# A change to a kernel

A Trainium2 kernel in raw Bass. Each change is traced through the code before it is run; then its result is given, and at the end why.

## The inputs

From the reference program:

~~~python
kernel_name = 'mk_adaln_d1_jaxref_r8_f4a0f6'
~~~

The reference program's inputs, by name, type and shape:

~~~text
L0_attn_x: float32 [2, 1024, 256]
L0_attn_Wq: float32 [256, 2048]
L0_attn_bq: float32 [2048]
L0_attn_Wk: float32 [256, 2048]
L0_attn_bk: float32 [2048]
L0_attn_Wv: float32 [256, 2048]
L0_attn_bv: float32 [2048]
L0_attn_Wo: float32 [2048, 256]
L0_attn_bo: float32 [256]
L0_ffn_wq_gate: int32 [704, 256]
L0_ffn_s_gate: float32 [704]
L0_ffn_wq_up: int32 [704, 256]
L0_ffn_s_up: float32 [704]
L0_ffn_wq_down: int32 [256, 704]
L0_ffn_s_down: float32 [256]
L0_c: float32 [2, 256]
L0_wmod: float32 [256, 1536]
~~~

## The kernel

This version passes the check below. Parts that the changes do not touch are left out, as marked.

~~~python
from contextlib import ExitStack
import numpy as np
import concourse.bass as bass
from concourse import mybir
F32 = mybir.dt.float32
F32R = mybir.dt.float32r
BF16 = mybir.dt.bfloat16
I32 = mybir.dt.int32
ALU = mybir.AluOpType
ACT = mybir.ActivationFunctionType
AX = mybir.AxisListType.X
P = 128
BATCH, SEQ, DIM = 2, 1024, 256
HEADS, DH = 16, 128
# ... lines 15 to 17 left out
KT = DIM // P
NQ = SEQ // P
NTT = TOK // P
CH = 512
NCH = TOK // CH
HM = (HID + P - 1) // P
HLAST = HID - (HM - 1) * P
FULL = HM - 1
PAIRS = HEADS // 2
UNITS = 2 * BATCH
# ... lines 28 to 30 left out
SCALE = DH ** -0.5
# ... lines 32 to 34 left out
COL_BQ, COL_BK, COL_BV = 0, HEADS, 2 * HEADS
COL_C = 3 * HEADS
COL_SG = COL_C + BATCH * KT
COL_SU = COL_SG + HM
COL_SD = COL_SU + HM
NCOLS = COL_SD + KT
SROWS = NCOLS - COL_SG
MOD_SA, MOD_CA, MOD_SB, MOD_CB, MOD_GA, MOD_GB = (KT * j for j in range(6))
LATE_PAIRS = [(which, p) for p in range(HM // 2) for which in range(2)]
DOWN_PAIRS = HM // 2
GU = 8
# ... lines 46 to 63 left out
T_GROUPS = [0 if s in SIDE_STEPS else (t + 4) // 4 for s, t in enumerate(ORDER)]
T_UNIT = sum(T_GROUPS)
def first_group(u, step):
    here = T_GROUPS if u != ALL_UNITS - 1 else [(t + 4) // 4 for t in ORDER]
    return sum(here[:step])
# ... lines 69 to 107 stand in the diff
        make:W10- turn:3.1 turn:4.0 make:W11- scores:6 make:D1 turn:5.0 scores:7 make:D2 turn:5.1""",
    SCALAR_PLAN: """out:K0+ exp:7- turn:6.0- exp:0 out:Q0+ turn:7.0- turn:7.1- high:P0- turn:0.0 exp:1 exp:2
        high:P1- turn:1.0 turn:1.1 exp:3 turn:2.0 exp:4 gated:0 out:D0 turn:3.0
        exp:5 turn:3.1 turn:4.0 out:D1 exp:6 turn:5.0 out:D2 turn:5.1""",
    VECTOR_PLAN: """largest:3 max:0 turn:6.0- turn:7.0- turn:7.1- max:1 low:P0- max:2 turn:0.0 moments:0
        low:P1- max:3 sum:W00- turn:1.0 width:X max:4 turn:1.1 turn:2.0 sum:W01- max:5 turn:3.0 sum:W10- turn:3.1 turn:4.0
        sum:W11- max:6 max:7 turn:5.0 turn:5.1"""}
ENDING = {
    TENSOR_PLAN: """turn:6.0- turn:7.0- turn:7.1- make:P0- make:P1- xn2:0 xn2:1 make:W00- make:W01- make:W10- make:W11-
        xn2:2 xn2:3 ffn:0 ffn:1 ffn:2 ffn:3 ffn:4 ffn:5""",
    SCALAR_PLAN: """exp:7- turn:6.0- turn:7.0- turn:7.1- silu_table:0 high:P0- normal:0 normal:1 normal:2 normal:3
        normal:4 normal:5 normal:6 normal:7 high:P1- h2out:0 h2out:1 h2out:2 silu:0 h2out:3 silu:1 gu:0 silu:2 gu:1 silu:3 gu:2
# ... lines 120 to 128 stand in the diff
    plan = last.get(u, {}).get(plan, plan)
    for token in plan.split():
        what, name = token.rstrip("+-").split(":")
        v = u + {"+": 1, "-": -1}.get(token[-1], 0)
        if what == "split":
            which = "QKVO".index(name)
            n = v // UNITS + (which != WO)
            if v % UNITS == (0 if which == WO else 2) and n < PAIRS and v < ALL_UNITS:
                out.append((what, which, n))
        elif name[0] in "LDXB":
            kind = {"L": "late", "D": "down", "X": "width", "B": "bias"}[name[0]]
            out.append((what, v, (kind, int(name[1:] or 0))))
        elif what in ("float", "largest", "moments", "newton", "normal", "ffn", "silu", "gu", "xn", "xout", "xlow",
                      "gates", "bias", "gated", "xn2", "h2out", "silu_table", "mods"):
            out.append((what, v, (int(name),)))
        elif name[0] in "KQ":
# ... lines 145 to 148 left out
        elif what in ("side", "back"):
# ... lines 150 to 165 left out
FIRST_QK = [("qk", 0, 1, 0), ("qk", 0, 0, 0), ("qk", 0, 1, 1), ("qk", 0, 0, 1)]
FIRST_V = [("v", 0, 0), ("v", 0, 1)]
BEFORE_LOOP = FIRST_QK + FIRST_V + [piece for what, _, piece in unit_plan(TENSOR_PLAN, 0) if what == "make"]
PIECES = FIRST_QK + FIRST_V + [piece for u in range(ALL_UNITS + 1) for what, _, piece in unit_plan(TENSOR_PLAN, u)
                               if what == "make"]
PIECE_AT = {piece: n for n, piece in enumerate(PIECES)}
RANK = {piece: sum(other[0] == piece[0] for other in PIECES[:n]) for piece, n in PIECE_AT.items()}
PER_PASS = {"qk": 4 * UNITS, "v": 2 * UNITS, "pv": 2 * UNITS, "wo": 4 * UNITS, "gate": 0, "bias": 0, "late": 0, "down": 0, "width": 0}
PIECES_PER_PASS = sum(PER_PASS.values())
class Span:
# ... lines 176 to 180 left out
    def count(self, n, per_round):
        return n if self.i is None else self.i * per_round + (n - per_round)
    def pieces(self, piece):
        return self.count(PIECE_AT[piece] + 1, PIECES_PER_PASS)
    def rank(self, piece, more=0):
        return self.count(RANK[piece] + more, PER_PASS[piece[0]])
    def bank(self, piece):
        return PIECE_AT[piece] % 2
    def before(self, piece):
        n = PIECE_AT[piece]
        return PIECES[n - 2] if n >= 2 else None
    def tiles(self, u, step):
        return self.count(u * NQ + step, TILES)
    def passes(self, n):
# ... lines 195 to 200 stand in the diff
        return self.count((u + 1) * each, UNITS * each)
def unit_batch(u):
    return u // 2 % BATCH
def build(nc, x, wq, bq, wk, bk, wv, bv, wo, bo, wq_gate, s_gate, wq_up, s_up, wq_down, s_down, c, wmod,
          cos, sin, out):
    with ExitStack() as ctx:
        def sem(name):
            return ctx.enter_context(nc.semaphore(name))
        base = (nc.sbuf_base + 31) // 32 * 32
        KB = 1024
        A_HTH, A_HTL, A_Y = 0, 16 * KB, 32 * KB
        A_QK, A_V, A_PT = 48 * KB, 80 * KB, 112 * KB
        A_W, A_ROPE, A_RAW, A_P, A_SMALL = 148 * KB, 172 * KB, 188 * KB, 194 * KB, 194 * KB + 512 * P_BLOCKS
# ... lines 214 to 216 left out
        def at(name, offset, shape, dt):
            return nc.alloc_sbuf_tensor_at(name, shape, dt, offset=base + offset)
# ... lines 219 to 221 left out
            small_at[0] += (size + 31) // 32 * 32
            return t
        hT_hi = at("hT_hi", A_HTH, [P, KT, TOK], F32R)
        hT_lo = at("hT_lo", A_HTL, [P, KT, TOK], F32R)
# ... lines 226 to 231 stand in the diff
        pT_lo = at("pT_lo", A_PT + 18 * KB, [P, NQ + 1, CH], F32R)
        w_hi = at("w_hi", A_W, [P, 3, KT, 2 * DH], F32R)
        w_lo = at("w_lo", A_W + 6 * KB, [P, 3, KT, 2 * DH], F32R)
        wo_hi = at("wo_hi", A_WO, [P, 2, DIM], F32R)
        wo_lo = at("wo_lo", A_WO + 2 * KB, [P, 2, DIM], F32R)
        o_hi = at("o_hi", A_O, [P, 2, CH], F32R)
        o_lo = at("o_lo", A_O + 4 * KB, [P, 2, CH], F32R)
        cos_sb = at("cos_sb", A_ROPE, [P, SEQ], F32)
        sin_sb = at("sin_sb", A_ROPE + 4 * KB, [P, SEQ], F32)
        straight = at("straight", A_ROPE + 8 * KB, [P, 2, CH], F32)
        swapped = at("swapped", A_ROPE + 12 * KB, [P, 2, CH], F32)
# ... lines 243 to 250 left out
        cols = small("cols", [P, NCOLS], F32)
        bq_s = small("bq_s", [P, HEADS], F32)
# ... lines 253 to 310 left out
        largest = small("largest", [P, 7], F32)
# ... lines 312 to 318 left out
        ps_r = ctx.enter_context(nc.psum_tensor("ps_r", [P, 2, CH], F32))
# ... lines 320 to 330 left out
        raw_ready = [sem(f"raw_{x}_ready") for x in ("wq", "wk", "wv", "wo")]
# ... lines 332 to 337 left out
        mod_ready = sem("mod_ready")
# ... lines 339 to 349 left out
        w_hi_ready = [sem(f"{x}_hi_ready") for x in ("wq", "wk", "wv", "wo")]
        w_ready = [sem(f"{x}_ready") for x in ("wq", "wk", "wv", "wo")]
        scores_ready = sem("scores_ready")
        max_ready = sem("max_ready")
        exp_ready = sem("exp_ready")
# ... lines 355 to 360 stand in the diff
        side_hi_ready = {t: sem(f"side_hi_ready{t}") for t in SIDE}
        side_ready = {t: sem(f"side_ready{t}") for t in SIDE}
        piece_made = sem("piece_made")
        y_added = sem("y_added")
        straight_ready = sem("straight_ready")
        swapped_ready = [sem(f"swapped_ready{n}") for n in range(2)]
        first_swapped = [sem(f"first_swapped{n}") for n in range(4)]
        rotated = sem("rotated")
        qk_sum = sem("qk_sum")
        qk_hi_ready = sem("qk_hi_ready")
        qk_ready = sem("qk_ready")
# ... lines 372 to 416 left out
        w_buffers = [(w_raw[:, j, :, :], w_hi[:, j, :, :], w_lo[:, j, :, :]) for j in range(3)]
# ... lines 418 to 428 left out
        def rope_buffers(piece):
            return (straight_b, swapped_b) if piece in FIRST_QK[2:] else (straight, swapped)
# ... lines 431 to 454 left out
        def _(sp):
            def load_w(j, n):
# ... lines 457 to 460 left out
                sp.dma_start(w_buffers[j][0], src).then_inc(raw_ready[j], 16)
            def load_x(n):
                sp.dma_start(x_in[:, 4 * n:4 * n + 4, :], x_t[:, 4 * n:4 * n + 4, :]).then_inc(x_ready[n], 16)
            def load_mod(j, part, done):
                sp.dma_start(wmod_a[:, :, j, :], wmod_t[:, :, part, :]).then_inc(done, 16)
            sp.dma_start(c_rows[:, :], c.rearrange("b (k p) -> (b k) p", p=P)).then_inc(c_ready, 16)
# ... lines 467 to 477 left out
            sp.dma_start(cos_sb[:, :], cos).then_inc(tables_ready, 16)
            sp.dma_start(sin_sb[:, :], sin).then_inc(tables_ready, 16)
# ... lines 480 to 482 left out
            for j, part in enumerate((2, 5)):
                sp.dma_start(wmod_g[:, :, j, :], wmod_t[:, :, part, :]).then_inc(wmod_b_ready, 16)
            sp.wait_ge(zeroed, 1)
            for src, r0 in ((s_gate, 0), (s_up, HM)):
                sp.dma_start(s_rows[r0:r0 + HM - 1, :], src[0:(HM - 1) * P].rearrange("(m p) -> m p", p=P))\
                    .then_inc(s_rows_ready, 16)
                sp.dma_start(s_rows[r0 + HM - 1:r0 + HM, 0:HLAST],
                             src[(HM - 1) * P:HID].rearrange("(a p) -> a p", a=1)).then_inc(s_rows_ready, 16)
            sp.dma_start(s_rows[2 * HM:SROWS, :], s_down.rearrange("(k p) -> k p", p=P)).then_inc(s_rows_ready, 16)
            def swap_halves(ps, piece):
# ... lines 493 to 498 stand in the diff
                        .then_inc(first_swapped[RANK[piece]] if piece in FIRST_QK else swapped_ready[q], 16)
            def move_squares(ps, u, step):
                t = ORDER[step]
                sp.wait_ge(squares_ready, ps.sides(u, step, 1))
                sp.dma_start(side_out[SIDE.index(t)], squares[:, 0:(t + 1) * P]).then_inc(side_written[t], 16)
            def move_back(ps, u, step):
                t = ORDER[step]
                sp.wait_ge(side_written[t], ps.units_done(u, 16))
                dst = side_p[SIDE_SLOT[t]][:, 0:(t + 1) * P].rearrange("p (i f) -> p i f", i=P // SQUARE)
                src = side_out[SIDE.index(t)].rearrange("(i p) (j f) -> j p i f", p=SQUARE, j=P // SQUARE)
                for j in range(P // SQUARE):
                    sp.dma_start(dst[j * SQUARE:j * SQUARE + SQUARE, :, :], src[j]).then_inc(side_landed[t], 16)
            def run(ps):
                for u in ps.units:
# ... lines 513 to 520 left out
                    if n < PAIRS and u % UNITS == 1:
                        for j, shared in ((WK, WK), (WQ, WQ), (WV, WO)):
                            sp.wait_ge(w_ready[shared], ps.passes(n))
                            load_w(j, ps.passes(n))
                    if n < PAIRS and u % UNITS == 2:
                        sp.wait_ge(w_ready[WV], ps.passes(n + 1))
# ... lines 527 to 531 left out
            sp.dma_start(wo_all[:, :, :], wo_t).then_inc(wo_all_ready, 16)
            sp.wait_ge(w_ready[WV], 1)
# ... lines 534 to 537 left out
            sp.wait_ge(piece_made, PIECE_AT[("qk", ALL_UNITS - 3, 0, 1)] + 1)
            for n, src in enumerate((wq_gate, wq_up)):
                sp.dma_start(int_main[n][:, :, :], src[0:4 * P, :].rearrange("(m p) d -> p m d", p=P))\
                    .then_inc(ints_ready[n], 16)
                sp.dma_start(int_rest[:, n, 0, :], src[4 * P:5 * P, :]).then_inc(ints_ready[2], 16)
                sp.dma_start(int_rest[0:HLAST, n, 1, :], src[5 * P:HID, :]).then_inc(ints_ready[2], 16)
            run(Span(ALL_UNITS - 3, ALL_UNITS - 2))
            for j in range(4):
                sp.wait_ge(w_ready[j], PAIRS)
            down_src = wq_down.rearrange("(k p) h -> p k h", p=P)
            sp.dma_start(int_down[:, :, 0:HID], down_src).then_inc(ints_ready[3], 16)
            sp.dma_start(int_down[:, :, HID:HM * P], down_src[:, :, FULL * P:HID]).then_inc(ints_ready[3], 16)
            run(Span(ALL_UNITS - 2, ALL_UNITS - 1))
            def load_x2(n):
                sp.dma_start(x2[:, 4 * n:4 * n + 4, :], x_t[:, 4 * n:4 * n + 4, :]).then_inc(x2_in_ready[n], 16)
            sp.wait_ge(scores_ready, (ALL_UNITS - 1) * NQ)
            load_x2(0)
            load_x2(1)
            sp.wait_ge(scores_ready, ALL_UNITS * NQ)
            load_x2(2)
            load_x2(3)
            for first, size in OUT_TILES:
                sp.wait_ge(out_ready, first + size)
                sp.dma_start(out_t[:, first:first + size, :], y[:, first:first + size, :]).then_inc(stored, 16)
            sp.wait_ge(stored, 16 * len(OUT_TILES))
        @block.gpsimd
        def _(pool):
            pool.memset(s_rows[:, :], 0.0).then_inc(zeroed, 1)
            pool.memset(largest[:, :], 0.0).then_inc(largest_cleared, 1)
# ... lines 567 to 570 left out
                               pattern=[[-1, P]], channel_multiplier=1).then_inc(consts_ready, 1)
            pool.affine_select(out=mask_wide[:, SEQ - P:SEQ], in_=mask_wide[:, SEQ - P:SEQ], compare_op=ALU.is_ge,
                               fill=MASKED, base=0, pattern=[[-1, P]], channel_multiplier=1).then_inc(mask_ready, 1)
            def w_low(j, n):
                raw, hi, lo = w_buffers[j]
# ... lines 576 to 594 stand in the diff
                    pool.wait_ge(hT_ready, GROUPS4)
                pool.wait_ge(side_hi_ready[t], ps.units_done(u))
                pool.tensor_tensor(turned_at(t, 0, t + 1)(pT_lo).rearrange("p k (i c) -> p k i c", c=SQUARE), from_squares(side_p[SIDE_SLOT[t]], t)[:, t::-1, :, :],
# ... lines 598 to 604 stand in the diff
                buf = rope_buffers(piece)[1][:, n % 2, :]
                pool.wait_ge(first_swapped[n], 32)
                pool.tensor_tensor(buf, buf, sin_sb[:, piece[3] * CH:piece[3] * CH + CH], ALU.mult).then_inc(rotated, 1)
            def run(ps):
                for what, x, piece in ps.work(POOL_PLAN):
                    if what == "rotate":
                        rotate(ps, piece)
                    elif what == "low":
                        qk_low(ps, piece)
                    elif what == "side":
# ... lines 615 to 628 left out
            def add_rows(n, chain):
# ... lines 630 to 632 left out
                pool.tensor_tensor(x2[part], x2[part], y[part], ALU.add).then_inc(x2_ready, 1)
            def gate_wo():
                hi, lo = wo_hi[:, 1, :], wo_lo[:, 1, :]
                pool.wait_ge(piece_made, PIECE_AT[("wo", ALL_UNITS - 3, 1, 1)] + 1)
                pool.tensor_tensor(gated[:, :], hi.bitcast(F32), lo.bitcast(F32), ALU.add).then_inc(pool_chain, 1)
                pool.wait_ge(pool_chain, 5)
                pool.tensor_tensor(gated[:, :], gated[:, :], g_row[0][:, 1, :], ALU.mult).then_inc(gated_ready, 1)
            def gate_wo_low():
                pool.wait_ge(gated_hi_ready, 1)
                pool.tensor_tensor(wo_lo[:, 1, :], gated[:, :], wo_hi[:, 1, :].bitcast(F32), ALU.subtract).then_inc(wo_gated, 1)
# ... lines 643 to 658 left out
            def h2_low(n):
                pool.wait_ge(h2_hi_ready, n + 1)
                part = (slice(None), n % KT, slice(n // KT * CH, n // KT * CH + CH))
                pool.tensor_tensor(hT_lo[part], h2_at(n), hT_hi[part].bitcast(F32), ALU.subtract).then_inc(h2_ready, 1)
# ... lines 663 to 676 left out
            for n in range(NCH * HM - 2):
# ... lines 678 to 683 left out
                low = gu_lo[:, n % GU, :]
                if size == HLAST:
                    low = gu_hi[HLAST:P, n % GU, :]
                    pool.wait_ge(gu_split, n)
                pool.tensor_tensor(low, gu_at(n, size), gu_hi[0:size, n % GU, :].bitcast(F32), ALU.subtract)\
                    .then_inc(gu_split, 1)
                if size == HLAST:
                    pool.wait_ge(gu_split, n + 1)
        @block.scalar
# ... lines 693 to 710 stand in the diff
                                     ps_r[:, ps.bank(piece), :].rearrange("p (b n) -> p b n", b=BATCH), ACT.Copy)\
                    .then_inc(g_ready, 1)
            def qk_high(ps, piece):
# ... lines 714 to 720 stand in the diff
                nc.scalar.activation(v_hi[:, pb % BATCH, 2 * j:2 * j + 2, :],
                                     ps_r[:, ps.bank(piece), :].rearrange("p (t n) -> p t n", t=2),
                                     ACT.Copy).then_inc(v_hi_ready, 1)
            def o_high(ps, piece):
                act.wait_ge(piece_made, ps.pieces(piece))
                nc.scalar.activation(o_hi[:, piece[2], :], ps_r[:, ps.bank(piece), :], ACT.Copy).then_inc(o_hi_ready, 1)
            def col_out(first, size, n, src):
                act.wait_ge(cols_turned, n)
                nc.scalar.activation(cols[:, first:first + size], src[:, 0:size], ACT.Copy).then_inc(cols_ready, 1)
            def mod_out(n, src):
                first, last = ((MOD_SA, MOD_SB), (MOD_SB, MOD_GB + KT))[n]
                nc.scalar.activation(mod[:, first:last, :], src[:, 0:(last - first) * BATCH].rearrange("p (j b) -> p j b", b=BATCH),
                                     ACT.Copy).then_inc(mod_ready, 1)
# ... lines 734 to 745 left out
            def h_out(n):
# ... lines 747 to 752 left out
                nc.scalar.activation(hT_hi[:, k, n // KT * CH:n // KT * CH + CH], src, ACT.Identity, bias=shift,
                                     scale=gain).then_inc(hhi_ready, 1)
            col_out(COL_C, BATCH * KT, 1, ps_s[:, 0, COLS_BANK[0]:SEQ])
            act.wait_ge(cols_ready, 1)
            nc.scalar.activation(tanh_c[:, :], cols[:, COL_C:COL_SG], ACT.Tanh, scale=0.5).then_inc(tanh_ready, 1)
# ... lines 758 to 833 left out
            def down_out(ps, piece):
                n, bank = piece[1], ps.bank(piece)
# ... lines 836 to 838 left out
            def normal(t):
                act.wait_ge(rstd2_ready, t // 8 + 1)
                nc.scalar.activation(xn2[t // 4][:, t % 4, :], x2[:, t, :], ACT.Identity, bias=shift_x2[:, t:t + 1],
                                     scale=rstd[:, t:t + 1]).then_inc(xn2_ready, 1)
            def h2_parts(n, src):
# ... lines 844 to 846 left out
                nc.scalar.activation(hT_hi[:, k, n // KT * CH:n // KT * CH + CH], src, ACT.Identity, bias=shift,
                                     scale=gain).then_inc(h2_hi_ready, 1)
# ... lines 849 to 853 left out
            def gate_silu(n):
# ... lines 855 to 859 left out
                nc.scalar.activation(silu_g[0:size, n % 2, :], ps_s[0:size, n % 2, 0:CH], ACT.Silu,
                                     scale=cols[0:size, COL_SG + m:COL_SG + m + 1])\
# ... lines 862 to 926 left out
        def _(dve):
# ... lines 928 to 943 left out
            def spreads(last, tiles):
# ... lines 945 to 949 left out
                nc.vector.tensor_scalar(var[:, part], mv[:, part, 1], EPS, None, ALU.add).then_inc(var_ready, 1)
# ... lines 951 to 967 left out
            nc.vector.tensor_scalar(silu_c[:, :], silu_c[:, :], 0.5, None, ALU.mult).then_inc(silu_ready, 1)
            norm(x_in, lambda t: xn[:, t, :], range(NTT // 2), lambda n: dve.wait_ge(x_ready[n], 16), xn_ready)
            def gains(n):
                part = (slice(None), slice((MOD_CA, MOD_CB)[n], (MOD_CA, MOD_CB)[n] + KT), slice(None))
                dve.wait_ge(mod_ready, n + 1)
                nc.vector.tensor_scalar(mod[part], mod[part], 1.0, None, ALU.add).then_inc(gain_ready, 1)
            gains(0)
            dve.wait_ge(cols_ready, 2)
            nc.vector.tensor_scalar(bq_s[:, :], cols[:, COL_BQ:COL_BQ + HEADS], SCALE, None, ALU.mult).then_inc(bq_ready, 1)
            def h_low(n):
                dve.wait_ge(hhi_ready, n + 1)
# ... lines 979 to 984 stand in the diff
                    dve.wait_ge(x_ready[2 + n // 2], 16)
                    for t in range(NTT // 2 + 2 * n, NTT // 2 + 2 * n + 4):
                        last = nc.vector.bn_stats(bn[:, t, :], x_in[:, t, :])
                h_low(n)
            spreads(last, range(NTT // 2, NTT))
            reciprocal_roots(range(NTT // 2, NTT))
            nc.vector.scalar_tensor_tensor(shift_x2[:, late], mv[:, late, 0], -1.0, rstd[:, late], ALU.mult, ALU.mult)\
                .then_inc(shift_ready, 1)
            def qk_add(ps, piece):
                q = RANK[piece] % 2
# ... lines 995 to 1000 stand in the diff
                part = (slice(None), pb % BATCH, slice(2 * j, 2 * j + 2), slice(None))
                nc.vector.tensor_tensor(v_lo[part], ps_r[:, ps.bank(piece), :].rearrange("p (t n) -> p t n", t=2),
                                        v_hi[part].bitcast(F32), ALU.subtract).then_inc(v_ready, 1)
            def o_low(ps, piece):
                chunk = piece[2]
                dve.wait_ge(o_hi_ready, ps.rank(piece, 1))
                nc.vector.tensor_tensor(o_lo[:, chunk, :], ps_r[:, ps.bank(piece), :], o_hi[:, chunk, :].bitcast(F32),
                                        ALU.subtract).then_inc(o_ready, 1)
            def cosine(n):
                buf = rope_buffers(FIRST_QK[n])[0][:, n % 2, :]
                dve.wait_ge(first_swapped[n], 32)
                link(nc.vector.tensor_tensor(buf, buf, cos_sb[:, FIRST_QK[n][3] * CH:FIRST_QK[n][3] * CH + CH], ALU.mult))
            def first_low(n):
                _, unit, which, chunk = FIRST_QK[n]
                dve.wait_ge(qk_hi_ready, n + 1)
                hi, lo = qk_at(unit % 2, which, chunk * CH, CH)
                nc.vector.tensor_tensor(lo, rope_buffers(FIRST_QK[n])[0][:, n % 2, :], hi.bitcast(F32), ALU.subtract)\
                    .then_inc(qk_ready, 1)
# ... lines 1019 to 1037 left out
            def bias_row(ps, piece):
                dve.wait_ge(piece_made, ps.pieces(piece))
# ... lines 1040 to 1046 left out
            def gate_columns():
                gains(1)
                dve.wait_ge(cols_ready, 3)
                gates, scaled = mod[:, MOD_GA:MOD_GB + KT, :], mod[:, MOD_GB:MOD_GB + KT, :]
# ... lines 1051 to 1054 left out
                nc.vector.tensor_tensor(scaled, scaled, cols[:, COL_SD:COL_SD + KT, None].broadcast_to([P, KT, BATCH]),
                                        ALU.mult).then_inc(gates_ready, 1)
            def turn_low(ps, u, step, j):
# ... lines 1058 to 1062 left out
                nc.vector.tensor_tensor(
                    turned_at(t, k0, k1)(pT_lo),
                    ps_t[:, (first_group(u, step) + j) % 2, 0:(k1 - k0) * P].rearrange("p (k q) -> p k q", q=P),
                    turned_at(t, k0, k1)(pT_hi).bitcast(F32), ALU.subtract).then_inc(pT_ready, 1)
# ... lines 1067 to 1079 left out
            def wo_add(ps, piece):
                _, u, chunk, j = piece
# ... lines 1082 to 1088 left out
                total = y
                if u == ALL_UNITS - 1:
                    dve.wait_ge(x2_ready, 3 + chunk)
                    total = x2
# ... lines 1093 to 1133 left out
            def weights_max(which):
# ... lines 1135 to 1143 left out
                else:
                    link(nc.vector.tensor_reduce(largest[:, 6:7], f_down[:, :, :].rearrange("p k h -> p (k h)"), AX, ALU.max,
                                                 apply_absolute_value=True))
                    nc.vector.tensor_reduce(largest_of[:, :], largest[:, :], AX, ALU.max).then_inc(largest_ready, 1)
            def weights_width(ps, piece):
                dve.wait_ge(piece_made, ps.pieces(piece))
# ... lines 1150 to 1164 left out
            def do(ps, what, x, piece):
# ... lines 1166 to 1177 left out
                elif what == "width":
                    weights_width(ps, piece)
                elif what == "ffn":
                    gate_times_up(*piece)
                elif what == "xlow":
# ... lines 1183 to 1190 stand in the diff
            run(Span(0, 1))
            with dve.Fori(0, LAST) as i:
                run(Span(1, 1 + UNITS, i))
            run(Span(1 + LAST * UNITS, ALL_UNITS + 1))
            def finish(first, size, src):
                part = (slice(None), slice(first, first + size), slice(None))
                link(nc.vector.tensor_tensor(src, src, g_row[1][:, first // NQ, None, :].broadcast_to([P, size, DIM]), ALU.mult))
                ins = nc.vector.tensor_tensor(y[part], src, x2[part], ALU.add)
# ... lines 1199 to 1210 left out
            nc.vector.tensor_tensor(gu_lo[:, (last - 1) % GU, :], gu_at(last - 1, P),
                                    gu_hi[:, (last - 1) % GU, :].bitcast(F32), ALU.subtract).then_inc(gu_split, 1)
            dve.wait_ge(gu_hi_ready, last + 1)
            dve.wait_ge(gu_split, last)
            nc.vector.tensor_tensor(gu_hi[HLAST:P, last % GU, :], gu_at(last, HLAST),
                                    gu_hi[0:HLAST, last % GU, :].bitcast(F32), ALU.subtract).then_inc(gu_split, 1)
# ... lines 1217 to 1220 left out
        def _(pe):
# ... lines 1222 to 1229 left out
                if mlo is None:
                    return nc.tensor.matmul(out, slo, mhi, start=False, stop=last)
                return nc.tensor.matmul(out, shi, mlo, start=False, stop=last)
            def wait_bank(ps, piece):
                old = ps.before(piece)
# ... lines 1235 to 1241 stand in the diff
                    pe.wait_ge(o_ready, ps.rank(old, 1))
                elif old[0] == "gate":
                    pe.wait_ge(g_ready, ps.rank(old, 1))
                elif old[0] == "late":
                    pe.wait_ge(late_full, old[1] + 1)
                elif old[0] == "down":
                    pe.wait_ge(down_full, old[1] + 1)
                elif old[0] == "width":
                    pe.wait_ge(wide_ready, 1)
                elif old[0] == "bias":
                    pe.wait_ge(attn_bias_ready, old[1] + 1)
                else:
                    pe.wait_ge(y_added, ps.rank(old, 2))
# ... lines 1255 to 1258 left out
            def make(ps, piece):
                wait_bank(ps, piece)
                dst = ps_r[:, ps.bank(piece), :]
                if piece[0] == "qk":
                    _, u, which, chunk = piece
                    if u % UNITS == 0 and chunk == 0:
                        pe.wait_ge(w_ready[which], ps.passes(u // UNITS + 1))
# ... lines 1266 to 1268 left out
                elif piece[0] == "v":
                    _, pb, j = piece
                    if pb == 1:
                        pe.wait_ge(hT_ready, GROUPS4 // 2 + KT * (j // 2 + 1))
                    if pb % BATCH == 0 and j == 0:
                        pe.wait_ge(w_ready[WV], ps.passes(pb // BATCH + 1))
# ... lines 1275 to 1279 left out
                elif piece[0] == "pv":
                    _, u, chunk = piece
                    b, d0 = unit_batch(u), u % 2 * DH
                    if u % 2 == 0 and chunk == 0:
                        pe.wait_ge(v_ready, ps.rank(("v", u // 2, 3), 1))
# ... lines 1285 to 1304 left out
                elif piece[0] == "down":
                    pe.wait_ge(wf_ready[3], 1)
                    for m in (2 * piece[1], 2 * piece[1] + 1):
                        for k in range(KT):
                            at_ = m % 2 * DIM + k * P
# ... lines 1310 to 1326 left out
                else:
                    _, u, chunk, j = piece
# ... lines 1329 to 1340 left out
            def scores(ps, u, step):
# ... lines 1342 to 1354 left out
            def turn(ps, u, step, j):
# ... lines 1356 to 1359 left out
                bank = (first_group(u, step) + j) % 2
# ... lines 1361 to 1364 left out
                for k in range(k0, k1):
                    at_ = (k if t < 4 else k0 + k1 - 1 - k) - k0
# ... lines 1367 to 1372 left out
            def modulation(n, dst):
                for j in ((0, 1), (2, 3, 4, 5))[n]:
                    for k in range(KT):
                        for kk in range(KT):
                            at_ = (KT * (j - 2 * n) + k) * BATCH
# ... lines 1378 to 1461 left out
            def down_part(out, t, chunk, m, wide_weights):
                slot, at_ = (chunk * HM + m) % GU, t * P
                hi, lo = gu_hi[:, slot, at_:at_ + P], gu_lo[:, slot, at_:at_ + P]
# ... lines 1465 to 1495 left out
            def gate_up_part(dst, chunk, k, weights, wide_weights):
                hi, lo = h_at(k, chunk * CH, CH)
# ... lines 1498 to 1533 left out
def rotary_tables():
    inv_freq = np.float32(1.0) / (10000.0 ** (np.arange(0, DH, 2) / DH)).astype(np.float32)
    freqs = np.arange(SEQ, dtype=np.float32)[None, :] * inv_freq[:, None]
    cos = np.cos(freqs.astype(np.float64)).astype(np.float32)
# ... lines 1538 to 1542 left out
def kernel(**inputs):
# ... lines 1544 to 1547 left out
    cos, sin = rotary_tables()
# ... lines 1549 to 1556 left out
~~~

## The check

Each version is built for the chip and then run in the instruction-level simulator with its race detector on. The run must end, and the outputs must be finite and agree with the reference within bounds. A version can fail by a data race, a semaphore race, a deadlock, NaN or inf, wrong values, a read of memory that it has not written, or a refusal by the build. The simulator fills memory that was never written with NaN and refuses most reads of bytes that still belong to an earlier tile.

## Change 1, to the kernel above

~~~diff
--- before.py
+++ after.py
@@ -69,39 +69,37 @@
 T_TOTAL = (ALL_UNITS - 1) * T_UNIT + first_group(ALL_UNITS - 1, NQ)
 WQ, WK, WV, WO = range(4)
 TENSOR_PLAN = """make:K0+ make:Q0+ scores:0 turn:6.0- turn:7.0- scores:1 scores:2 turn:7.1- make:P0- turn:0.0
-        make:P1- scores:3 make:W00- make:K1+ scores:4 make:W01- turn:2.0 make:Q1+
-        make:W10- scores:5 make:W11- make:V0 turn:4.0 scores:6 make:V1 turn:5.0 scores:7
-        turn:5.1"""
-SCALAR_PLAN = """out:K0+ exp:7- turn:6.0- exp:0 split:V out:Q0+ turn:7.0- turn:7.1- high:P0- turn:0.0 exp:1 exp:2
-        high:P1- high:K0+ high:Q0+ exp:3 out:K1+ split:K turn:2.0 exp:4 out:Q1+
-        split:Q side:1 exp:5 turn:4.0 high:V0 high:K1+ high:V1 turn:5.0 exp:6 split:O side:3 turn:5.1 high:Q1+"""
-VECTOR_PLAN = """max:0 turn:6.0- turn:7.0- turn:7.1- max:1 low:P0- add:K0+ max:2 side:1 turn:0.0 add:Q0+ low:P1- max:3
-        sum:W00- max:4 sum:W01- turn:2.0 sum:W10- side:3 max:5 sum:W11- add:K1+
-        turn:4.0 max:6 low:V0 add:Q1+ low:V1 max:7 turn:5.0 turn:5.1"""
-POOL_PLAN = """rotate:K0+ split:V rotate:Q0+ low:K0+ low:Q0+ rotate:K1+ split:K rotate:Q1+ split:Q low:K1+ side:1 low:Q1+
+        make:K1+ scores:3 make:Q1+ scores:4 make:P1- make:W00- turn:2.0 scores:5 make:W01- make:W10- turn:4.0
+        scores:6 make:W11- make:V0 turn:5.0 scores:7 make:V1 turn:5.1"""
+SCALAR_PLAN = """out:K0+ exp:7- out:Q0+ turn:6.0- exp:0 turn:7.0- turn:7.1- split:V exp:1 exp:2 high:P0- turn:0.0
+        high:K0+ out:K1+ high:Q0+ out:Q1+ exp:3 split:K exp:4 split:Q high:K1+ high:P1- turn:2.0 high:Q1+
+        side:1 exp:5 turn:4.0 exp:6 high:V0 side:3 split:O turn:5.0 high:V1 turn:5.1"""
+VECTOR_PLAN = """cos:K0+ cos:Q0+ max:0 turn:6.0- max:1 turn:7.0- max:2 turn:7.1- low:P0- side:1 turn:0.0 cos:K1+ max:3
+        cos:Q1+ max:4 side:3 low:P1- sum:W00- turn:2.0 max:5 split:Q sum:W01- sum:W10- turn:4.0 sum:W11- max:6 low:V0
+        turn:5.0 max:7 low:V1 turn:5.1"""
+POOL_PLAN = """rotate:K0+ rotate:Q0+ low:K0+ low:Q0+ split:V rotate:K1+ rotate:Q1+ split:K low:K1+ low:Q1+ side:1
         side:3 split:O"""
-SYNC_PLAN = """swap:K0+ swap:Q0+ side:1 back:1 swap:K1+ swap:Q1+ side:3 back:3"""
+SYNC_PLAN = """swap:K0+ swap:Q0+ side:1 swap:K1+ swap:Q1+ back:1 side:3 back:3"""
 PLANS_0 = {
     TENSOR_PLAN: """make:P0- make:P1- mods:1 scores:0 xn:4 make:K0+ xn:5 scores:1 make:Q0+ xn:6 xn:7 scores:2 scores:3
         make:B0 turn:0.0 make:B1 scores:4 make:K1+ turn:2.0 scores:5 make:Q1+ make:V0
         turn:4.0 scores:6 make:V1 turn:5.0 scores:7 turn:5.1""",
     SCALAR_PLAN: """exp:0 out:K0+ xout:4 xout:5 exp:1 out:Q0+ xout:6 xout:7 exp:2 turn:0.0 exp:3 high:K0+ high:Q0+
-        side:1 exp:4 out:K1+ turn:2.0 out:Q1+ exp:5 turn:4.0 high:V0 high:V1 high:K1+ turn:5.0 exp:6 split:O side:3 turn:5.1 high:Q1+""",
-    VECTOR_PLAN: """max:0 max:1 xlow:4 xlow:5 max:2 side:1 max:3 add:K0+ xlow:6 xlow:7 turn:0.0 sum:B0 add:Q0+ sum:B1
-        max:4 gates:0 turn:2.0 side:3 max:5
-        turn:4.0 max:6 low:V0 add:K1+ low:V1 max:7 turn:5.0 add:Q1+ turn:5.1""",
-    POOL_PLAN: """rotate:K0+ rotate:Q0+ low:K0+ low:Q0+ rotate:K1+ rotate:Q1+ low:K1+ side:1 low:Q1+ side:3 bias:0 split:O"""}
+        exp:4 out:K1+ turn:2.0 out:Q1+ side:1 exp:5 turn:4.0 high:V0 high:V1 high:K1+ turn:5.0 exp:6 split:O side:3 turn:5.1 high:Q1+""",
+    VECTOR_PLAN: """max:0 cos:K0+ max:1 xlow:4 cos:Q0+ xlow:5 max:2 side:1 max:3 xlow:6 xlow:7 turn:0.0 sum:B0 sum:B1
+        max:4 gates:0 cos:K1+ turn:2.0 side:3 max:5 cos:Q1+
+        turn:4.0 max:6 low:V0 low:V1 max:7 turn:5.0 turn:5.1""",
+    POOL_PLAN: """rotate:K0+ rotate:Q0+ low:K0+ low:Q0+ rotate:K1+ rotate:Q1+ low:K1+ low:Q1+ side:1 side:3 bias:0 split:O"""}
 PLANS_30 = {
     TENSOR_PLAN: """make:K0+ make:Q0+ scores:0 turn:6.0- turn:7.0- scores:1 scores:2 turn:7.1- make:P0- turn:0.0
-        make:P1- scores:3 make:W00- make:K1+ scores:4 make:W01- turn:2.0 make:Q1+
-        make:W10- scores:5 make:W11- make:L0 make:L1 turn:4.0 scores:6 make:L2 make:L3 turn:5.0 scores:7
-        make:L4 turn:5.1 make:L5""",
-    SCALAR_PLAN: """out:K0+ exp:7- turn:6.0- exp:0 out:Q0+ turn:7.0- turn:7.1- float:3 high:P0- turn:0.0 exp:1 exp:2
-        high:P1- high:K0+ high:Q0+ exp:3 out:K1+ turn:2.0 exp:4 out:Q1+
-        side:1 exp:5 out:L0 turn:4.0 out:L1 high:K1+ out:L2 turn:5.0 out:L3 exp:6 side:3 turn:5.1 out:L4 high:Q1+ out:L5""",
-    VECTOR_PLAN: """largest:0 max:0 turn:6.0- turn:7.0- turn:7.1- max:1 low:P0- add:K0+ max:2 side:1 turn:0.0 add:Q0+ largest:1
-        low:P1- max:3 sum:W00- max:4 sum:W01- turn:2.0 sum:W10- side:3 max:5 sum:W11- add:K1+
-        turn:4.0 max:6 largest:2 add:Q1+ max:7 turn:5.0 turn:5.1"""}
+        make:K1+ scores:3 make:Q1+ scores:4 make:P1- make:W00- turn:2.0 scores:5 make:W01- make:W10- turn:4.0 make:L0 make:W11-
+        make:L1 scores:6 make:L2 make:L3 turn:5.0 scores:7 make:L4 turn:5.1 make:L5""",
+    SCALAR_PLAN: """out:K0+ exp:7- out:Q0+ turn:6.0- exp:0 turn:7.0- turn:7.1- float:3 exp:1 exp:2 high:P0- turn:0.0
+        high:K0+ out:K1+ high:Q0+ out:Q1+ exp:3 exp:4 high:K1+ high:P1- turn:2.0 high:Q1+
+        side:1 exp:5 turn:4.0 out:L0 out:L1 out:L2 turn:5.0 out:L3 exp:6 side:3 turn:5.1 out:L4 out:L5""",
+    VECTOR_PLAN: """cos:K0+ cos:Q0+ largest:0 max:0 turn:6.0- max:1 turn:7.0- max:2 turn:7.1- low:P0- side:1 turn:0.0 cos:K1+ max:3
+        cos:Q1+ max:4 side:3 low:P1- sum:W00- turn:2.0 max:5 sum:W01- sum:W10- largest:1 turn:4.0 max:6 sum:W11- largest:2 max:7
+        turn:5.0 turn:5.1"""}
 PLANS_31 = {
     TENSOR_PLAN: """make:K0+ make:Q0+ scores:0 turn:6.0- turn:7.0- scores:1 scores:2 turn:7.1- make:P0- turn:0.0
         make:P1- scores:3 turn:1.0 make:W00- make:X scores:4 turn:1.1 turn:2.0 make:W01- scores:5 make:D0 turn:3.0
@@ -120,9 +118,9 @@
         silu:4 gu:3 silu:5 gu:4""",
     VECTOR_PLAN: """turn:6.0- turn:7.0- turn:7.1- moments:1 newton:0 low:P0- low:P1- sum:W00- sum:W01-
         sum:W10- sum:W11- moments:2 ffn:0 ffn:1 moments:3 ffn:2 newton:2 ffn:3 ffn:4 ffn:5"""}
-UNIT_29 = {SCALAR_PLAN: """out:K0+ exp:7- turn:6.0- exp:0 out:Q0+ turn:7.0- turn:7.1- high:P0- turn:0.0 exp:1 float:0 exp:2
-        high:P1- high:K0+ high:Q0+ exp:3 float:1 out:K1+ turn:2.0 exp:4 out:Q1+ float:2
-        side:1 exp:5 turn:4.0 high:V0 high:K1+ high:V1 turn:5.0 exp:6 side:3 turn:5.1 high:Q1+"""}
+UNIT_29 = {SCALAR_PLAN: """out:K0+ exp:7- out:Q0+ turn:6.0- exp:0 turn:7.0- turn:7.1- exp:1 exp:2 high:P0- turn:0.0
+        high:K0+ out:K1+ high:Q0+ out:Q1+ exp:3 float:0 exp:4 high:K1+ high:P1- turn:2.0 float:1 high:Q1+
+        side:1 exp:5 turn:4.0 exp:6 high:V0 side:3 float:2 turn:5.0 high:V1 turn:5.1"""}
 def unit_plan(plan, u):
     out = []
     last = {0: PLANS_0, ALL_UNITS - 3: UNIT_29, ALL_UNITS - 2: PLANS_30, ALL_UNITS - 1: PLANS_31, ALL_UNITS: ENDING}
@@ -195,6 +193,10 @@
         return self.count(n, 1)
     def groups(self, u, step, more=0):
         return self.count(u * T_UNIT + first_group(u, step) + more, UNITS * T_UNIT)
+    def swaps(self, piece, earlier=0):
+        return self.count((RANK[piece] - 4 - earlier) // 2 * 32 + 32, PER_PASS["qk"] // 2 * 32)
+    def cosines(self, piece):
+        return self.count(RANK[piece] - 3, PER_PASS["qk"])
     def sides(self, u, step, more=0):
         return self.count(u * N_SIDE + sum(s < step for s in SIDE_STEPS) + more, UNITS * N_SIDE)
     def units_done(self, u, each=1):
@@ -226,6 +228,7 @@
         y = at("y", A_Y, [P, NTT, DIM], F32)
         qk_hi = at("qk_hi", A_QK, [P, 2, 2, SEQ], F32R)
         qk_lo = at("qk_lo", A_QK + 16 * KB, [P, 2, 2, SEQ], F32R)
+        qk_cos = at("qk_cos", A_QK + 16 * KB, [P, 2, 2, SEQ], F32)
         v_hi = at("v_hi", A_V, [P, BATCH, NQ, 2 * DH], F32R)
         v_lo = at("v_lo", A_V + 16 * KB, [P, BATCH, NQ, 2 * DH], F32R)
         pT_hi = at("pT_hi", A_PT, [P, NQ + 1, CH], F32R)
@@ -355,6 +358,7 @@
         turned = sem("turned")
         pT_hi_ready = sem("pT_hi_ready")
         pT_ready = sem("pT_ready")
+        cos_ready = sem("cos_ready")
         squares_ready = sem("squares_ready")
         side_written = {t: sem(f"side_written{t}") for t in SIDE}
         side_landed = {t: sem(f"side_landed{t}") for t in SIDE}
@@ -493,6 +497,9 @@
                 q = RANK[piece] % 2
                 src, dst = rope_buffers(piece)
                 sp.wait_ge(straight_ready, ps.rank(piece, 1))
+                if RANK[piece] >= 6:
+                    sp.nop(nofuse=True)
+                    sp.wait_ge(qk_ready, ps.rank(piece, -1))
                 half = DH // 2
                 for a, b in ((0, half), (half, 0)):
                     sp.dma_start(dst[a:a + half, q, :], src[b:b + half, q, :])\
@@ -576,19 +583,19 @@
                 pool.wait_ge(w_hi_ready[j], n + 1)
                 pool.tensor_tensor(lo, raw, hi.bitcast(F32), ALU.subtract).then_inc(w_ready[j], 1)
             def rotate(ps, piece):
-                q, chunk = RANK[piece] % 2, piece[3]
-                pool.wait_ge(swapped_ready[q], ps.count((RANK[piece] - 4) // 2 * 32 + 32, PER_PASS["qk"] // 2 * 32))
-                cs = slice(chunk * CH, chunk * CH + CH)
-                pool.tensor_tensor(swapped[:, q, :], swapped[:, q, :], sin_sb[:, cs], ALU.mult)
-                pool.tensor_tensor(straight[:, q, :], straight[:, q, :], cos_sb[:, cs], ALU.mult).then_inc(rotated, 1)
+                _, unit, which, chunk = piece
+                q = RANK[piece] % 2
+                pool.wait_ge(swapped_ready[q], ps.swaps(piece))
+                at_ = slice(chunk * CH, chunk * CH + CH)
+                pool.tensor_tensor(swapped[:, q, :], swapped[:, q, :], sin_sb[:, at_], ALU.mult).then_inc(rotated, 1)
+                pool.wait_ge(cos_ready, ps.cosines(piece))
+                pool.wait_ge(rotated, ps.rank(piece, 1))
+                pool.tensor_tensor(swapped[:, q, :], swapped[:, q, :], qk_cos[:, unit % 2, which, at_], ALU.add).then_inc(qk_sum, 1)
             def qk_low(ps, piece):
                 _, unit, which, chunk = piece
-                if piece == ("qk", 1, 1, 0):
-                    pool.wait_ge(mod_ready, 2)
                 pool.wait_ge(qk_hi_ready, ps.rank(piece, 1))
                 hi, lo = qk_at(unit % 2, which, chunk * CH, CH)
-                pool.tensor_tensor(lo, rope_buffers(piece)[0][:, RANK[piece] % 2, :], hi.bitcast(F32), ALU.subtract)\
-                    .then_inc(qk_ready, 1)
+                pool.tensor_tensor(lo, swapped[:, RANK[piece] % 2, :], hi.bitcast(F32), ALU.subtract).then_inc(qk_ready, 1)
             def side_low(ps, u, step):
                 t = ORDER[step]
                 if u == 0:
@@ -598,7 +605,6 @@
                                    turned_at(t, 0, t + 1)(pT_hi).bitcast(F32).rearrange("p k (i c) -> p k i c", c=SQUARE),
                                    ALU.subtract).then_inc(side_ready[t], 1)
             w_low(WK, 0)
-            w_low(WQ, 0)
             w_low(WV, 0)
             pool.wait_ge(tables_ready, 32)
             for n, piece in enumerate(FIRST_QK):
@@ -693,18 +699,20 @@
         def _(act):
             def w_high(j):
                 raw, hi, _ = w_buffers[j]
-                nc.scalar.activation(hi, raw, ACT.Copy).then_inc(w_hi_ready[j], 1)
+                nc.scalar.activation(hi, raw, ACT.Copy, scale=SCALE if j == WQ else 1.0).then_inc(w_hi_ready[j], 1)
             def qk_out(ps, piece):
                 _, unit, which, _ = piece
                 q = RANK[piece] % 2
                 act.wait_ge(piece_made, ps.pieces(piece))
-                if RANK[piece] >= 4:
+                if RANK[piece] >= 6:
+                    act.wait_ge(swapped_ready[q], ps.swaps(piece, 2))
+                elif RANK[piece] >= 4:
                     act.wait_ge(qk_ready, ps.rank(piece, -1))
                 act.nop(nofuse=True)
                 head = ps.count(unit // UNITS * 2 + unit % 2, 2)
                 bias = (bq_s if which == 0 else cols[:, COL_BK:COL_BK + HEADS])[:, bass.ds(head, 1)]
-                nc.scalar.activation(rope_buffers(piece)[0][:, q, :], ps_r[:, ps.bank(piece), :], ACT.Identity, bias=bias,
-                                     scale=SCALE if which == 0 else 1.0).then_inc(straight_ready, 1)
+                nc.scalar.activation(rope_buffers(piece)[0][:, q, :], ps_r[:, ps.bank(piece), :], ACT.Identity, bias=bias)\
+                    .then_inc(straight_ready, 1)
             def gate_out(ps, piece):
                 act.wait_ge(piece_made, ps.pieces(piece))
                 nc.scalar.activation(g_row[piece[1]][:, :, :],
@@ -714,7 +722,8 @@
                 _, unit, which, chunk = piece
                 act.wait_ge(qk_sum, ps.rank(piece, 1))
                 hi, _ = qk_at(unit % 2, which, chunk * CH, CH)
-                nc.scalar.activation(hi, rope_buffers(piece)[0][:, RANK[piece] % 2, :], ACT.Copy).then_inc(qk_hi_ready, 1)
+                total = rope_buffers(piece)[0] if piece in FIRST_QK else swapped
+                nc.scalar.activation(hi, total[:, RANK[piece] % 2, :], ACT.Copy).then_inc(qk_hi_ready, 1)
             def v_high(ps, piece):
                 _, pb, j = piece
                 act.wait_ge(piece_made, ps.pieces(piece))
@@ -979,6 +988,11 @@
                 part = (slice(None), n % KT, slice(n // KT * CH, n // KT * CH + CH))
                 nc.vector.tensor_tensor(hT_lo[part], h32[:, n % 4, :], hT_hi[part].bitcast(F32), ALU.subtract)\
                     .then_inc(hT_ready, 1)
+            def wq_low(n):
+                raw, hi, lo = w_buffers[WQ]
+                dve.wait_ge(w_hi_ready[WQ], n + 1)
+                nc.vector.scalar_tensor_tensor(lo, raw, SCALE, hi.bitcast(F32), ALU.mult, ALU.subtract).then_inc(w_ready[WQ], 1)
+            wq_low(0)
             late = slice(NTT // 2, NTT)
             for n in range(GROUPS4 // 2):
                 if n in (0, 2):
@@ -995,6 +1009,17 @@
                 here, there = rope_buffers(piece)
                 dve.wait_ge(rotated, ps.rank(piece, 1))
                 nc.vector.tensor_tensor(here[:, q, :], here[:, q, :], there[:, q, :], ALU.add).then_inc(qk_sum, 1)
+            def qk_cosine(ps, piece):
+                _, unit, which, chunk = piece
+                if unit == 1:
+                    dve.wait_ge(mod_ready, 2)
+                dve.wait_ge(straight_ready, ps.rank(piece, 1))
+                dve.nop(nofuse=True)
+                head = ps.count(unit // UNITS * 2 + unit % 2, 2)
+                bias = (bq_s if which == 0 else cols[:, COL_BK:COL_BK + HEADS])[:, bass.ds(head, 1)]
+                at_ = slice(chunk * CH, chunk * CH + CH)
+                nc.vector.scalar_tensor_tensor(qk_cos[:, unit % 2, which, at_], ps_r[:, ps.bank(piece), :], bias, cos_sb[:, at_],
+                                               ALU.add, ALU.mult).then_inc(cos_ready, 1)
             def v_low(ps, piece):
                 _, pb, j = piece
                 dve.wait_ge(v_hi_ready, ps.rank(piece, 1))
@@ -1183,8 +1208,10 @@
                     h_low(*piece)
                 elif what == "gates":
                     gate_columns()
+                elif what == "split":
+                    wq_low(ps.passes(piece))
                 else:
-                    {"qk": qk_add, "v": v_low, "pv": o_low, "wo": wo_add, "bias": bias_row}[piece[0]](ps, piece)
+                    {"qk": qk_cosine, "v": v_low, "pv": o_low, "wo": wo_add, "bias": bias_row}[piece[0]](ps, piece)
             def run(ps):
                 for work in ps.work(VECTOR_PLAN):
                     do(ps, *work)
@@ -1235,7 +1262,10 @@
                 if old is None:
                     return
                 if old[0] == "qk":
-                    pe.wait_ge(straight_ready, ps.rank(old, 1))
+                    if old in FIRST_QK:
+                        pe.wait_ge(straight_ready, ps.rank(old, 1))
+                    else:
+                        pe.wait_ge(cos_ready, ps.cosines(old))
                 elif old[0] == "v":
                     pe.wait_ge(v_ready, ps.rank(old, 1))
                 elif old[0] == "pv":
~~~

### Trace

1. Hunks in order.
- Plans: K1+/Q1+ pieces move ahead of P1-. `add:` tokens become `cos:`. WQ's low split moves from the Pool plan to the Vector plan. `back:1` moves behind `swap:Q1+`. PLANS_0, PLANS_30 and UNIT_29 are reordered.
- `swaps` and `cosines`: new counts.
- `qk_cos`: F32 alias of `qk_lo`, [P,2,2,SEQ], 16 KiB.
- `cos_ready`: new semaphore.
- SP swap: waits `qk_ready` from rank 6 on.
- Pool `rotate`: sine product, then sum with `qk_cos`. `qk_low` reads `swapped`. `w_low(WQ, 0)` is gone.
- Scalar: `w_high` scales WQ. `qk_out` loses its scale and waits `swapped_ready`. `qk_high` reads `swapped`.
- Vector: `wq_low`, `qk_cosine`, and a dispatch branch.
- PE `wait_bank`: `cos_ready` for later qk pieces.

2. Counts. UNITS is 4, so PER_PASS["qk"] is 16. `swaps` at rank 4 gives 0+32 = 32, and at rank 6 gives 64, with two DMAs of 16 per swap. A body rank of 24 gives (20//2)*32+32 = 352, less 256 = 96 on the first trip, which is what rank 8 needs directly (4//2*32+32). `cosines`: rank 4 gives 1, rank 8 gives 5, and 24 gives 21-16 = 5. The last trips follow linearly. `earlier=2` at rank 6 gives 32, the swap of rank 4. All agree.

3. Does `qk_cos` overwrite `qk_lo` still in use? `cos:K0+` in unit u writes the half of unit u+1, last read by the scores of unit u-1. It waits `straight_ready`, which follows `piece_made` of K0+. PE issued that after those scores, and the Trainium skill's TensorE page says matmuls complete in program order. The same bytes then go cosine, Pool add, Scalar `qk_high` (on `qk_sum`), Pool low (on `qk_hi_ready`). The low write therefore follows the read of the cosine.

4. Unit 1's half at start-up: the removed Pool guard `pool.wait_ge(mod_ready, 2)` returns as `if unit == 1: dve.wait_ge(mod_ready, 2)`. The write now comes much earlier, right after `max:0`, while `xn:6` and `xn:7` are pending. The addresses of `xn` and `wmod_*` are left out. `h32` is likely not there, since in the old plan Pool's K0+ low was not ordered after `xlow:6` either. The printed lines show no overlap, but a risk remains.

5. PSUM bank. Scalar reads `ps_r` first. `qk_cosine` waits `straight_ready` at the piece's rank+1, so the two reads do not collide. PE waits `cos_ready` of the old piece, which implies both. FIRST_QK pieces have no `qk_cosine` and keep `straight_ready`. DVE has one PSUM input (in0), an SBUF column scalar and an SBUF table, which is legal.

6. `straight[q]`: its only reader after rank 3 is the swap DMA, so `swapped_ready[q] >= swaps(piece, 2)` suffices. Ranks 4 and 5 wait `qk_ready` 3 and 4, covering FIRST ranks 0 and 1. `swapped[q]`: the swap of rank r waits `qk_ready` r-1, the low of rank r-2, and that low waited for Scalar's high. Ranks 4 and 5 inherit this through `straight_ready`.

7. Do two engines mix increments? `qk_sum` and `qk_ready` take four from DVE, then Pool's. Pool's rank 4 sum waits `cos_ready` 1, and DVE issues that after its FIRST work, so the order is fixed. `rotated` comes from Pool only. Pool waits on it before the add, which also guards its own read after write. `cos_ready` comes from DVE alone, in the order K0, Q0, K1, Q1 in every plan.

8. Weights. Scaled hi is `raw*SCALE`, lo is `raw*SCALE - hi`, and `bq_s` is already scaled, so the Q projection keeps its value. For the later passes DVE `split:Q` calls `wq_low(ps.passes(n))` and waits `w_hi_ready[WQ]` at n+1. Scalar's `split:Q` follows `out:Q1+`, so the last matmul on the old weights is done. `split:K` follows `out:K1+`, and `split:O` follows `exp:6`, behind `sum:W11-`. The initial `wq_low(0)` replaces Pool's. Scalar's matching `w_high` call is unprinted, but it existed to feed Pool.

9. Side tiles. `back:1` rewrites `side_p`, which Pool's side:1 of the former unit reads. Pool now runs `low:K1+ low:Q1+ side:1 side:3`. SP reaches `back:1` only after `swap:K1+`, whose wait needs this unit's K0+ low, later on Pool than both sides. That closes the reuse. Scalar's side read is covered by Pool's `side_hi_ready` wait.

10. Deadlock, middle unit. `out:K0+` and `out:Q0+` allow both cosines, then max:0, and exp:0 frees scores:2. ACT's turn:7.1- comes after exp:0, and DVE's after max:2. P0- waits cos K0, K1+ waits cos Q0, Q1+ waits low P0-. high:K0+ needs swap, rotate and cosine, all available. out:K1+ needs the K0 swap, and cos K1 and max:3 follow. P1- waits cos K1, W00- waits cos Q1. ACT high:K1+ needs Pool's `split:K`, whose hi is earlier on ACT. side:1 on ACT needs `back:1`, behind swap Q1+, whose `out:Q1+` precedes side:1. No cycle.

11. Deadlock, unit 0. B0 waits cos K0, B1 cos Q0, V0 cos K1, V1 cos Q1. DVE has cos Q1 before low V0. ACT has out:Q1+ before side:1, as SP now requires. Pool's side:1 sits behind low:Q1+, and thus behind ACT's final high:Q1+, but ACT's side:3 needs only SP's landing. It drains.

12. Unit 30. Banks alternate W10 0, L0 1, W11 0, L1 1. L1 waits out:L0, after ACT turn:4.0 and exp:5, both reachable. L2 waits sum:W11-, after max:6, whose scores:6 precede L2. Sixteen pieces keep parity. The destination of `out:L` is unprinted, but it formerly preceded high:Q1+, so it is not a rotary buffer.

13. `pT` and `p`. P1- still precedes turn:2.0 on PE, and ACT's turn:2.0 follows high:P1-. exp:1 and exp:2 now precede ACT's turn:0.0. The waits that guard the `p` blocks are left out. PE's turn:0.0 depends on nothing behind exp:2, so an explicit wait there would not lock.

14. Table and bias reads on DVE: `cos_sb` was already ordered by Pool's `tables_ready` wait through `rotated`, and `bq_s` by Scalar's chain. `rope_buffers` for FIRST pieces still gives the first-piece total to `qk_high`.

15. Weighing: no fault follows from printed lines. The riskiest access is the early `qk_cos` write in unit 1's half, guarded by `mod_ready` 2. Next come the `exp` reorderings with unseen waits. If either fails, it would be a race. The forecast is a pass.

Verdict before the run: it passes the check (chance of passing: 74 in 100).

### Result

The version passed the check. It also gave the right result on a Trainium2 chip.

## Why change 1 passed

A near version failed with a data race:

~~~text
PsumBankConflict: PSUM bank conflict (core 0): DVE READ(ps_r) and the earlier Activation READ(ps_r) both use PSUM bank 6, partitions 0-31, and nothing orders them: the earlier instruction is Activation instruction #41 and engine DVE is only synchronized with Activation instructions through #37.
Prior Instruction I-1094 : ACT Activation out=[dt.float32@straight_67_set:[[1024, 128], [1, 512]]] in=[dt.float32@ps_r_set:[[1024, 128], [1, 512]], dt.float32@cols_77_set+17:[[66, 128], [1, 1]], 1, 0] func=ActivationFunctionType.Identity  update:S[straight_ready]++1
[cut]
~~~

From that version to this one (the hunks that bear on the fault; 3 others are left out):

~~~diff
--- before.py
+++ after.py
@@ -1014,5 +1014,5 @@
                 if unit == 1:
                     dve.wait_ge(mod_ready, 2)
-                dve.wait_ge(piece_made, ps.pieces(piece))
+                dve.wait_ge(straight_ready, ps.rank(piece, 1))
                 dve.nop(nofuse=True)
                 head = ps.count(unit // UNITS * 2 + unit % 2, 2)
@@ -1263,6 +1263,7 @@
                     return
                 if old[0] == "qk":
-                    pe.wait_ge(straight_ready, ps.rank(old, 1))
-                    if old not in FIRST_QK:
+                    if old in FIRST_QK:
+                        pe.wait_ge(straight_ready, ps.rank(old, 1))
+                    else:
                         pe.wait_ge(cos_ready, ps.cosines(old))
                 elif old[0] == "v":
~~~

The easiest place to break is the new second reader of a `ps_r` bank. `qk_out` on Scalar copies the bank to `straight`, and `qk_cosine` on Vector now reads the same bank. What keeps them apart is `dve.wait_ge(straight_ready, ps.rank(piece, 1))`: `straight_ready` is incremented by the Scalar activation itself, so the Vector read starts after that read has completed.

The near version waited `dve.wait_ge(piece_made, ps.pieces(piece))`, which orders Vector only after the matmuls. Its message says so: DVE READ and Activation READ of bank 6, with DVE synchronized only through Activation #37 while the other reader is #41. The printed instruction writes `straight_67` and increments `straight_ready`. Its bias at `cols_77_set+17` is the K bias of head 1 (`COL_BK` is 16), so it is `qk_out` on a K piece of head 1, which units 1 and 3 share; the low instruction number #41 points to unit 1.

The rule comes from the message and from the Trainium skill's PSUM page: two engines in one bank and quadrant need an order, reads against reads included. With that chain, `wait_bank` can drop `straight_ready` for later pieces, since `cos_ready` implies it. On a chip the near version is not run; the page measures ScalarE read with VectorE read as a collision that mostly returns wrong data.

The trace in hindsight. The forecast was right. Step 5 decided it: it named both `ps_r` readers, the `straight_ready` wait between them, and why `cos_ready` covers the PE reuse. One sentence of step 10 is false: ACT's `high:K1+` does not need Pool's `split:K`. It waits for `qk_sum`, which `rotate:K1+` increments, and Pool runs `rotate:K1+` and `rotate:Q1+` before `split:K`; the split ahead of them is `split:V`, whose hi is also earlier on ACT, so the conclusion of no cycle is not changed. Recounted: `swaps` is 32, 64 and 96 at ranks 4, 6 and 8; `cosines` is 1 and 5 at ranks 4 and 8; unit 30 makes 12 - 2 + 6 = 16 pieces. Step 2's body rank 24 rests on how `Span` shifts units, which is left out. Steps 4, 8, 12 and 13 also lean on left-out lines: the placement of `xn` and `wmod_*`, Scalar's first `w_high` for WQ, the target of `out:L`, and the guards of the `p` blocks. The pass settles these for this version. Step 15 ranked the early `qk_cos` write above the bank pair, which the near version shows to be the sharper risk.

To carry over. When a change gives a PSUM bank a second reader on another engine, check that something orders one reader after the other reader's own instruction, as the wait on `straight_ready` does here; a shared wait on the matmul does not order the two reads.
